# A change to a kernel

A Trainium2 kernel in raw Bass. Each change is traced through the code before it is run; then its result is given, and at the end why.

## The inputs

From the reference program:

~~~python
kernel_name = 'mk_xattn_seq_d2_seqx_r4_9b0c7c'
~~~

The reference program's inputs, by name, type and shape:

~~~text
x: float32 [16, 256, 256]
ctx_1024: float32 [16, 77, 256]
mask_BxS_ff1: float32 [16, 256]
L0_xattn_sa_wq: float32 [256, 256]
L0_xattn_sa_wk: float32 [256, 256]
L0_xattn_sa_wv: float32 [256, 256]
L0_xattn_sa_wo: float32 [256, 256]
L0_xattn_ca_wq: float32 [256, 256]
L0_xattn_ca_wk: float32 [256, 256]
L0_xattn_ca_wv: float32 [256, 256]
L0_xattn_ca_wo: float32 [256, 256]
L0_xattn_ff_w1: float32 [1024, 256]
L0_xattn_ff_b1: float32 [1024]
L0_xattn_ff_w2: float32 [256, 1024]
L0_xattn_ff_b2: float32 [256]
L0_xattn_ln1_g: float32 [256]
L0_xattn_ln1_b: float32 [256]
L0_xattn_ln2_g: float32 [256]
L0_xattn_ln2_b: float32 [256]
L0_xattn_ln3_g: float32 [256]
L0_xattn_ln3_b: float32 [256]
L1_xattn_Wq: float32 [256, 256]
L1_xattn_bq: float32 [256]
L1_xattn_Wk: float32 [256, 256]
L1_xattn_bk: float32 [256]
L1_xattn_Wv: float32 [256, 256]
L1_xattn_bv: float32 [256]
L1_xattn_Wg: float32 [512, 256]
L1_xattn_bg: float32 [256]
~~~

## The kernel

This version passes the check below. Parts that the changes do not touch are left out, as marked.

~~~python
from contextlib import ExitStack
import concourse.bass as bass
from concourse import mybir
F32 = mybir.dt.float32
F32R = mybir.dt.float32r
BF16 = mybir.dt.bfloat16
I32 = mybir.dt.int32
ACT = mybir.ActivationFunctionType
ALU = mybir.AluOpType
AX = mybir.AxisListType
P = 128
B = 16
S = 256
SC = 77
D = 256
H = 16
DH = D // H
F = 1024
KT = D // P
QT = S // P
# ... lines 21 to 27 left out
TINY = 1e-30
ROOT_BITS, ROOT_SLOPE, ROOT_SHIFT = float(0x5F1FFFF9), -0.703952253, 2.38924456 * 0.703952253
TERMS = [(0, 0), (0, 1), (0, 2), (1, 0), (1, 1), (2, 0)]
# ... lines 31 to 37 stand in the diff
SCE = SC + 1
def f32(ap):
    return ap.bitcast(F32)
def atleast(eng, s, v):
    if not (isinstance(v, int) and v <= 0):
        eng.wait_ge(s, v)
class Sems:
    def __init__(self, nc):
        self.nc, self.held, self.n = nc, [], 0
    def stage(self, fn, *args, **kw):
        made = fn(self.nc, *args, **kw)
# ... lines 49 to 56 left out
def placed(nc, ctx, t, name, shape, ty):
    t.place[name] = -(-nc.sbuf_base // 32) * 32
    return ctx.enter_context(nc.sbuf_tensor(name, shape, ty))
def mm3(pe, out, a, b, kts, start=True, stop=True):
    last = None
    seq = [(kt, x, y) for kt in kts for x, y in ((0, 0), (1, 0), (0, 1))]
    for n, (kt, x, y) in enumerate(seq):
        last = pe.matmul(out, a(x, kt), b(y, kt), start=start and n == 0, stop=stop and n == len(seq) - 1)
    return last
def causal_head(nc, ctx, t):
    sb = lambda n, s, ty: placed(nc, ctx, t, "a_" + n, s, ty)
    t.xh = [sb(f"xh{i}", [P, KT, S], F32R) for i in range(2)]
    t.xl = [sb(f"xl{i}", [P, KT, S], F32R) for i in range(2)]
    t.parts = [sb(f"parts{i}", [P, 2, 3, KT, S], BF16) for i in range(2)]
    t.rest = sb("rest", [P, 2 * KT, S], F32)
# ... lines 72 to 78 stand in the diff
        for i in range(n):
            yield slice(row + i, row + n * DH, n), term, i
        row += n * DH
def context_products(nc, ctx, sem, t, a, sw, d):
    sb = lambda n, s, ty: ctx.enter_context(nc.sbuf_tensor("x_" + n, s, ty))
    ps = lambda n: ctx.enter_context(nc.psum_tensor("x_" + n, [P, 512], F32))
    A = lambda n: a["L0_xattn_" + n]
    NC = len(CCH)
# ... lines 87 to 99 left out
    parts = sb("parts", [P, 3, B, KT, SC], BF16)
    rest = [sb(f"rest{i}", [P, 512], F32) for i in range(2)]
# ... lines 102 to 107 left out
    colv = sb("colv", [P, 4], F32)
    bgr, bvr = sb("bgr", [1, D], F32), sb("bvr", [1, D], F32)
    rowf, row = sb("rowf", [1, 2 * D], F32), sb("row", [1, 2, 2 * D], F32R)
    cb0 = sb("cb0", [1, 1], F32)
    at_res = lambda n, s, ty, words: nc.alloc_sbuf_tensor_at("x_" + n, s, ty, offset=t.place["res"] + 4 * words)
# ... lines 113 to 118 stand in the diff
             "wqgh", "wqgl", "vec", "colv", "rowa", "rowb", "rowh", "rowl", "cb", "cbf", "cbh", "cbl", "vv", "vvc", "vs", "vsc")
    (s_pads, s_ch, s_cl, s_wh, s_wl, s_k, s_kp1, s_kr, s_kp2, s_kp3, s_wkq, s_wkqh, s_wkql, s_a, s_ah, s_al, s_w2, s_w2h, s_w2l, s_wqg,
     s_wqgh, s_wqgl, s_vec, s_colv, s_rowa, s_rowb, s_rowh, s_rowl, s_cb, s_cbf, s_cbh, s_cbl, s_vv, s_vvc, s_vs,
     s_vsc) = (sem("x_" + n) for n in names)
    k_stored, a_stored, g_stored, row_stored, cb_stored = (sem("x_stored_" + n) for n in ("k", "a", "g", "row", "cb"))
    split = [("cwk", cwk[0][:], cwk[1][:], 1.0), ("swq", sw[0][0][:], sw[0][1][:], SCALE), ("swk", sw[1][0][:], sw[1][1][:], 1.0),
             ("cwv", cwv[0][:], cwv[1][:], 1.0), ("wv", wvv[0][:, :, 0:D], wvv[1][:, :, 0:D], 1.0), ("swv", sw[2][0][:], sw[2][1][:], 1.0),
             ("swo", sw[3][0][:], sw[3][1][:], 1.0)]
    lay = lambda w: w.rearrange("(k p) c -> p k c", p=P)
    two = lambda v: v[:].rearrange("p (k s) -> p k s", k=KT)
    byb = lambda v, c0, cn: v[:, c0:c0 + cn].rearrange("p (b s) -> p b s", s=SC)
    with nc.Block() as block:
        @block.sync
        def _(sp):
            src = a["ctxT"].rearrange("(k p) c -> p k c", p=P)
            sp.dma_start(raw["wkT"], lay(a["WkT"])).then_inc(w_loaded["wkT"], 16)
            for i, (c0, cn) in enumerate(CCH):
                sp.dma_start(cf[:, :, c0:c0 + cn], src[:, :, c0:c0 + cn]).then_inc(c_loaded[i], 16)
            for n, w in (("cwv", A("ca_wv")), ("wv", a["L1_xattn_Wv"]), ("wg1", a["L1_xattn_Wg"][0:D, :]), ("swq", A("sa_wq")),
                         ("swk", A("sa_wk")), ("swv", A("sa_wv")), ("swo", A("sa_wo"))):
                sp.dma_start(raw[n], lay(w)).then_inc(w_loaded[n], 16)
            for i in range(2):
                sp.dma_start(t.x[i][:], a["xT"][i].rearrange("(k p) s -> p k s", p=P)).then_inc(t.x_loaded[i], 16)
            for n, v in t.rows.items():
                sp.dma_start(v[:], A(n).partition_broadcast(P)).then_inc(small, 16)
            for n, v in t.cols.items():
                sp.dma_start(v[:], a[n + "_col"]).then_inc(small, 16)
# ... lines 146 to 152 stand in the diff
            for rows, term, i in stack_rows():
                sp.dma_start(t.first_stack[0][rows].rearrange("r h s -> r (h s)"),
                             t.parts[0][:, 0, term].rearrange("p k s -> p (k s)")).then_inc(t.stacked[0], 16)
                sp.dma_start(t.first_stack[1][rows].rearrange("r h s -> r (h s)"),
                             t.parts[0][:, 1, i].rearrange("p k s -> p (k s)")).then_inc(t.stacked[0], 16)
            sp.wait_ge(s_rowl, 1)
            sp.dma_start(d.row, f32(row[:].rearrange("o x c -> o (x c)"))).then_inc(row_stored, 16)
            sp.wait_ge(s_cbl, NC)
            sp.wait_ge(s_pads, 2)
            sp.dma_start(d.cb, f32(cb[:].rearrange("o b x s -> o (b x s)"))).then_inc(cb_stored, 16)
            sp.wait_ge(s_wqgl, 1)
# ... lines 164 to 174 left out
        def _(pe):
            mt = nc.tensor.matmul
            def plain(out, a_, b_, start=True, stop=True):
                for kt in range(KT):
                    last = mt(out, a_(kt), b_(kt), start=start and kt == 0, stop=stop and kt == KT - 1, skip_group_check=True)
                return last
            def square(f, left, right):
                for ot in range(KT):
                    last = plain(fps[f][:, ot * D:(ot + 1) * D], lambda kt: raw[left][:, kt, ot * P:(ot + 1) * P], lambda kt: raw[right][:, kt, :])
                return last
# ... lines 185 to 193 stand in the diff
                if n == 0:
                    pe.wait_ge(s_wl, 1)
                if ot == 0:
                    pe.wait_ge(s_cl, c + 1)
# ... lines 198 to 203 stand in the diff
                plain(vec[:, ot:ot + 1], lambda kt: raw["wqT"][:, kt, ot * P:(ot + 1) * P], lambda kt: bk[:, kt:kt + 1])
                plain(vec[:, 2 + ot:3 + ot], lambda kt: raw["wkT"][:, kt, ot * P:(ot + 1) * P], lambda kt: bq[:, kt:kt + 1])
            plain(vec[0:1, 4:5], lambda kt: bq[:, kt:kt + 1], lambda kt: bk[:, kt:kt + 1])
            pe.wait_ge(w_loaded["wg1"], 16)
            plain(vec[0:1, D:2 * D], lambda kt: bv[:, kt:kt + 1], lambda kt: raw["wg2"][:, kt, :], stop=False)
# ... lines 209 to 220 stand in the diff
            for n in range(KT * NC):
                ot, c = divmod(n, NC)
                c0, cn = CCH[c]
                if n == NC:
                    project_qk(1)
                if n < 2:
                    pe.wait_ge(s_kr, KT * NC - 1 + n)
                atleast(pe, s_al, n - 1)
                mm3(nc.tensor, kps[n % 2][:, 0:cn], lambda x, kt: wkq[x][:, kt, ot * P:(ot + 1) * P],
                    lambda y, kt: (ch, cl)[y][:, kt, c0:c0 + cn], range(KT)).then_inc(s_a, 1)
            pe.wait_ge(s_colv, 1)
            for c, (c0, cn) in enumerate(CCH):
                if c < 2:
                    pe.wait_ge(s_al, KT * NC - 1 + c)
                atleast(pe, s_cbf, c - 1)
                plain(kps[c % 2][0:1, 0:cn], lambda kt: colv[:, 2 + kt:3 + kt], lambda kt: cf[:, kt, c0:c0 + cn]).then_inc(s_cb, 1)
# ... lines 237 to 251 stand in the diff
                act.dma_start(raw[n], lay(w)).then_inc(w_loaded[n], 16)
            act.dma_start(bgr[:], a["L1_xattn_bg"].unsqueeze(0)).then_inc(small, 16)
            act.dma_start(bvr[:], a["L1_xattn_bv"].unsqueeze(0)).then_inc(small, 16)
            def weight_high(i):
                n, hi, lo, s = split[i]
# ... lines 257 to 268 stand in the diff
                act.wait_ge(c_loaded[c], 16)
                nc.scalar.activation(ch[:, :, c0:c0 + cn], cf[:, :, c0:c0 + cn], ACT.Copy).then_inc(s_ch, 1)
            for n in range(KT * NC):
                ot, c = divmod(n, NC)
                c0, cn = CCH[c]
                act.wait_ge(s_k, n + 1)
                nc.scalar.activation(parts[:, 0, c0 // SC:(c0 + cn) // SC, ot, :], byb(kps[n % 2], 0, cn), ACT.Copy).then_inc(s_kp1, 1)
                act.wait_ge(s_kr, n + 1)
                nc.scalar.activation(parts[:, 1, c0 // SC:(c0 + cn) // SC, ot, :], byb(rest[n % 2], 0, cn), ACT.Copy).then_inc(s_kp2, 1)
# ... lines 278 to 282 left out
            nc.scalar.activation(wkq[0][:], two(fps[0]), ACT.Copy, scale=SCALE).then_inc(s_wkqh, 1)
            act.wait_ge(s_w2, 1)
            nc.scalar.activation(wvv[0][:, :, D:2 * D], two(fps[1]), ACT.Copy).then_inc(s_w2h, 1)
# ... lines 286 to 290 left out
            for n in range(KT * NC):
                ot, c = divmod(n, NC)
                c0, cn = CCH[c]
                act.wait_ge(s_a, n + 1)
                nc.scalar.activation(fold[:, c0 // SC:(c0 + cn) // SC, 0, ot, 0:SC], byb(kps[n % 2], 0, cn), ACT.Identity,
                                     bias=colv[:, ot:ot + 1]).then_inc(s_ah, 1)
                if n == NC:
                    part_one(1)
            act.wait_ge(s_cb, NC)
            for c, (c0, cn) in enumerate(CCH):
                act.wait_ge(s_cbf, c + 1)
                nc.scalar.activation(cb[:, c0 // SC:(c0 + cn) // SC, 0, 0:SC], byb(cbf, c0, cn), ACT.Copy).then_inc(s_cbh, 1)
            act.wait_ge(s_rowb, 1)
            nc.scalar.activation(row[:, 0, :], rowf[:], ACT.Copy).then_inc(s_rowh, 1)
            act.wait_ge(s_wqg, 1)
            nc.scalar.activation(wqg[:, 0, :, :], two(fps[0]), ACT.Copy).then_inc(s_wqgh, 1)
            for i in range(NTOK):
                r = rows_of(i)
                act.wait_ge(s_vv, i + 1)
                atleast(act, t.value_stored[i % NRING], 16 * 2 * (i // NRING))
# ... lines 311 to 316 stand in the diff
                    act.dma_start(d.fold.rearrange("p b x -> p (b x)"), f32(fold[:].rearrange("p b x k s -> p (b x k s)"))).then_inc(a_stored, 16)
        @block.vector
        def _(dve):
            def weight_low(i):
                n, hi, lo, s = split[i]
                dve.wait_ge(s_wh, i + 1)
                nc.vector.scalar_tensor_tensor(lo, raw[n], s, f32(hi), ALU.mult, ALU.subtract).then_inc(s_wl, 1)
            nc.vector.memset(t.first_stack[1][KS:KX].bitcast(F32), PAIR_OF_ONES)
            weight_low(0)
            for c, (c0, cn) in enumerate(CCH):
                dve.wait_ge(s_ch, c + 1)
                nc.vector.tensor_tensor(cl[:, :, c0:c0 + cn], cf[:, :, c0:c0 + cn], f32(ch[:, :, c0:c0 + cn]), ALU.subtract).then_inc(s_cl, 1)
            for n in range(KT * NC):
                ot, c = divmod(n, NC)
# ... lines 331 to 333 left out
                nc.vector.tensor_tensor(byb(rest[n % 2], 0, cn), byb(kps[n % 2], 0, cn), parts[:, 0, c0 // SC:(c0 + cn) // SC, ot, :],
                                        ALU.subtract).then_inc(s_kr, 1)
# ... lines 336 to 338 left out
            nc.vector.scalar_tensor_tensor(wkq[1][:], two(fps[0]), SCALE, f32(wkq[0][:]), ALU.mult, ALU.subtract).then_inc(s_wkql, 1)
            dve.wait_ge(s_vec, 1)
            nc.vector.tensor_scalar(colv[:, 0:2], vec[:, 0:2], SCALE, None, ALU.mult)
            nc.vector.tensor_scalar(cb0[:], vec[0:1, 4:5], 1.0, None, ALU.mult)
            nc.vector.tensor_scalar(colv[:, 2:4], vec[:, 2:4], 1.0, None, ALU.mult).then_inc(s_colv, 1)
            nc.vector.tensor_copy(rowf[:, 0:D], bvr[:])
            nc.vector.tensor_tensor(rowf[:, D:2 * D], vec[0:1, D:2 * D], bgr[:], ALU.add).then_inc(s_rowb, 1)
            dve.wait_ge(s_w2h, 1)
            nc.vector.tensor_tensor(wvv[1][:, :, D:2 * D], two(fps[1]), f32(wvv[0][:, :, D:2 * D]), ALU.subtract).then_inc(s_w2l, 1)
            weight_low(3)
            weight_low(4)
            def remainder(c):
# ... lines 351 to 357 stand in the diff
                ot, c = divmod(n, NC)
                c0, cn = CCH[c]
                dve.wait_ge(s_ah, n + 1)
                nc.vector.scalar_tensor_tensor(fold[:, c0 // SC:(c0 + cn) // SC, 1, ot, 0:SC], byb(kps[n % 2], 0, cn), colv[:, ot:ot + 1],
                                               f32(fold[:, c0 // SC:(c0 + cn) // SC, 0, ot, 0:SC]), ALU.add, ALU.subtract).then_inc(s_al, 1)
                if n == NC:
                    remainder(1)
            for c, (c0, cn) in enumerate(CCH):
                dve.wait_ge(s_cb, c + 1)
                nc.vector.tensor_scalar(cbf[:, c0:c0 + cn], kps[c % 2][0:1, 0:cn], cb0[:], SCALE, ALU.add, ALU.mult).then_inc(s_cbf, 1)
            for c, (c0, cn) in enumerate(CCH):
                dve.wait_ge(s_cbh, c + 1)
                nc.vector.tensor_tensor(cb[:, c0 // SC:(c0 + cn) // SC, 1, 0:SC], byb(cbf, c0, cn), f32(cb[:, c0 // SC:(c0 + cn) // SC, 0, 0:SC]),
                                        ALU.subtract).then_inc(s_cbl, 1)
            dve.wait_ge(s_rowh, 1)
            nc.vector.tensor_tensor(row[:, 1, :], rowf[:], f32(row[:, 0, :]), ALU.subtract).then_inc(s_rowl, 1)
            dve.wait_ge(s_wqgh, 1)
            nc.vector.tensor_tensor(wqg[:, 1, :, :], two(fps[0]), f32(wqg[:, 0, :, :]), ALU.subtract).then_inc(s_wqgl, 1)
            for i in range(NTOK):
                r = rows_of(i)
                dve.wait_ge(s_vs, i + 1)
                atleast(dve, t.value_stored[i % NRING], 16 * 2 * (i // NRING))
# ... lines 380 to 385 stand in the diff
            nc.gpsimd.memset(t.ident[:], 0.0).then_inc(const_zeroed, 1)
            nc.gpsimd.memset(t.identb[:], 0.0).then_inc(const_zeroed, 1)
# ... lines 388 to 391 left out
                                        pattern=[[-1, P]], channel_multiplier=1).then_inc(const_made, 1)
            nc.gpsimd.affine_select(out=t.maskb[:], in_=t.maskb[:], compare_op=ALU.is_ge, fill=MASK, base=0,
# ... lines 394 to 400 stand in the diff
                pool.wait_ge(s_kp2, n + 1)
                nc.gpsimd.tensor_tensor(parts[:, 2, c0 // SC:(c0 + cn) // SC, ot, :], byb(rest[n % 2], 0, cn),
                                        parts[:, 1, c0 // SC:(c0 + cn) // SC, ot, :], ALU.subtract).then_inc(s_kp3, 1)
                if n == 4:
# ... lines 405 to 415 stand in the diff
            part_two(1)
# ... lines 417 to 422 stand in the diff
    U, V, VS = 12, 8, 6
    NU = U * B
    NPT, NVP, NPX, NHID = 6, 4, 4, 3
# ... lines 426 to 431 left out
    xh, xl, parts, rest = t.xh, t.xl, t.parts, t.rest
    sq, sk = ([first] + [sb(f"{n}{i}", [KX, H, S], BF16) for i in range(1, NSTK)] for first, n in zip(t.first_stack, ("sq", "sk")))
    vpad = [sb(f"vpad{i}", [P, QT, H, 2 * DH], F32) for i in range(NVP)]
# ... lines 435 to 439 left out
    on = [sb(f"on{i}", [P, 8, 2, DH], F32) for i in range(2)]
    o = [sb(f"o{i}", [P, KT, S], F32) for i in range(2)]
    oh, ol = sb("oh", [P, KT, S], F32R), sb("ol", [P, KT, S], F32R)
    stat, stat2, stat3 = (sb(n, [P, 6], F32) for n in ("stat", "stat2", "stat3"))
    v2, y2, q2, w2_ = (sb(n, [P, QT], F32)[:] for n in ("var2", "root2", "prod2", "dev2"))
    rstd2 = sb("rstd2", [P, NT], F32)
    sps = [ps(f"s{i}", 512) for i in range(2)]
    pair = [ps(f"pair{i}", 1024) for i in range(2)]
    stps, avps = [v[:, 0:512] for v in pair], [v[:, 512:1024] for v in pair]
    misc = ps("misc", 1024)
    bank0, bank1 = misc[:, 0:512], misc[:, 512:1024]
    at = lambda n, s, ty, place, off=0: nc.alloc_sbuf_tensor_at("c_" + n, s, ty, offset=t.place[place] + off)
    half = H * S
    z1, z2 = (at(n, [P, QT, D], F32, x) for n, x in (("z1", "x0"), ("z2", "x1")))
    skx = [v[:].rearrange("p h s -> p (h s)")[:, 0:H * SC].rearrange("p (h s) -> p h s", h=H) for v in sk]
    vc = [v[0:SC, 0] for v in vpad]
    cxh, cxl = at("xh", [P, KT, S], F32R, "a_xh0"), at("xl", [P, KT, S], F32R, "a_xl0")
    fxh = [at("fxh0", [P, KT, S], F32R, "a_xh1"), at("fxh1", [P, KT, S], F32R, "a_pT4")]
    fxl = [at("fxl0", [P, KT, S], F32R, "a_xl1"), at("fxl1", [P, KT, S], F32R, "a_pT5")]
    cparts = [at(f"parts{i}", [P, 3, KT, S], BF16, f"a_parts{i}") for i in range(2)]
    crest = at("rest", [P, KT, S], F32, "a_rest")
# ... lines 461 to 495 left out
    sc, pt = sps[0], bank1
    turned_rows = lambda c: bank1 if c < LONE_H else bank0
    xo = lambda c: pair[0] if c < LONE_XO else pair[(c - LONE_XO + 1) % 2]
    stacks_dead = lambda eng, i: eng.wait_ge(c_st, V * (B - NSTK + i + 1))
    x_loaded = t.x_loaded
    res_loaded = [sem("res_loaded") for _ in range(2)]
    stacked = t.stacked
# ... lines 503 to 512 stand in the diff
    c_shifted = [sem("c_shift_rows") for _ in range(2)]
    c_wh, c_wl = sem("c_weight_high"), sem("c_weight_low")
    names = ("z", "zr", "h", "ht", "xh", "xl", "q", "p1", "r1", "p2", "p3", "score", "max", "mt", "mh", "ml", "scoreT", "exp",
# ... lines 516 to 523 left out
    names = ("nmr", "half", "onef", "one", "pad", "z", "zg", "h", "ht", "xh", "xl", "sc", "max", "exp", "rec", "p", "pt", "pth", "ptl",
# ... lines 525 to 527 left out
    real = lambda b: 0 <= b < B
    two = lambda v: v[:].rearrange("p (k s) -> p k s", k=KT)
# ... lines 530 to 573 left out
    with nc.Block() as block:
        @block.sync
        def _(sp):
            def load_x(c):
                atleast(sp, s_xl, c - 1)
                sp.dma_start(x[c % 2][:], xT_dram[c].rearrange("(k p) s -> p k s", p=P)).then_inc(x_loaded[c % 2], 16)
            def load_stacks(c):
                sp.wait_ge(s_p3, c + 1)
                atleast(sp, s_st, U * (c - NSTK + 1))
                q, k, done = sq[c % NSTK], sk[c % NSTK], stacked[c % NSTK]
                src = parts[c % 2]
                for rows, term, i in stack_rows():
                    sp.dma_start(q[rows].rearrange("r h s -> r (h s)"), src[:, 0, term].rearrange("p k s -> p (k s)")).then_inc(done, 16)
                    sp.dma_start(k[rows].rearrange("r h s -> r (h s)"), src[:, 1, i].rearrange("p k s -> p (k s)")).then_inc(done, 16)
            def load_keys(c):
                if c < NSTK:
                    sp.wait_ge(s_st, U * (B - NSTK + c + 1))
                atleast(sp, c_st, V * (c - NSTK + 1))
                row = 0
                for n in (3, 2, 1):
                    for term in range(n):
                        sp.dma_start(skx[c % NSTK][row + term:row + n * DH:n].rearrange("r h s -> r (h s)"),
                                     d.kc[:, term, c].rearrange("(d e) x -> d e x", d=DH)).then_inc(c_stacked[c % NSTK], 16)
                    row += n * DH
            def load_values(c):
                if c < NSTK:
                    sp.wait_ge(s_av, 4 * (B - NSTK + c + 1))
                atleast(sp, c_av, 4 * (c - NSTK + 1))
                sp.dma_start(vc[c % NSTK][:, :, 0:DH], d.vc[c * SC:(c + 1) * SC].rearrange("s (h d) -> s h d", d=DH)).then_inc(c_stacked[c % NSTK], 16)
# ... lines 603 to 606 left out
            def load_queries(c):
                sp.wait_ge(c_p3, c + 1)
                row = 0
                for term, n in ((0, 3), (1, 2), (2, 1)):
                    for i in range(n):
# ... lines 612 to 618 stand in the diff
                if real(n + 2):
                    if n + 2 >= EARLY:
                        load_stacks(n + 2)
# ... lines 622 to 666 left out
        def _(pe):
            mt = nc.tensor.matmul
            def scores(g):
# ... lines 670 to 673 left out
                if u == 0:
                    pe.wait_ge(stacked[c % NSTK], 16 * 12 * (c // NSTK + 1))
# ... lines 676 to 682 left out
                last.then_inc(s_s, 1)
            def turn_max(c):
                if not real(c):
                    return
                pe.wait_ge(s_max, U * (c + 1))
                pe.wait_ge(s_vev, min(c + 3, B))
                atleast(pe, c_xl, c - (B - 4))
                nc.tensor.transpose(bank0[:, 0:P], nm[c % 2][:], t.ident[:]).then_inc(s_mt, 1)
            def scores_turned(g):
# ... lines 692 to 704 left out
                last.then_inc(s_st, 1)
            def values(rr):
# ... lines 707 to 710 left out
                if rr == 0:
                    pe.wait_ge(v_ones, NVP)
                pe.wait_ge(s_sel, 3 * rr + 3)
                if r == 0:
                    pe.wait_ge(s_vev, c + 1)
# ... lines 716 to 724 left out
                last.then_inc(s_av, 1)
            def project_qk(c, i):
                if not real(c) or c < EARLY:
                    return
                if i == 0:
                    pe.wait_ge(s_xl, c + 1)
                    atleast(pe, s_vev, c)
                    atleast(pe, s_ml, c - 2)
                if i == 2:
                    pe.wait_ge(s_r1, 2 * c)
                    atleast(pe, s_res, c - 5)
                w, ot = divmod(i, 2)
                last = mm3(nc.tensor, misc[:, i * S:(i + 1) * S], lambda a, kt: (wq, wk)[w][a][:, kt, ot * P:(ot + 1) * P],
                           lambda a, kt: (xh, xl)[a][c % 2][:, kt, :], range(KT))
# ... lines 739 to 750 stand in the diff
                    last.then_inc(s_v, 1)
            def project_out(c, qt):
                if not real(c):
                    return
                if qt == 0:
                    pe.wait_ge(s_ol, c + 1)
                    pe.wait_ge(s_r1, 2 * min(c + 6, B))
# ... lines 758 to 760 left out
                last = mm3(nc.tensor, bank1[:, qt * D:(qt + 1) * D], lambda a, kt: (oh, ol)[a][:, kt, qt * P:(qt + 1) * P],
# ... lines 762 to 779 left out
            def turn_h(c):
# ... lines 781 to 783 left out
                if c == 0:
                    pe.wait_ge(s_vev, B)
                pe.wait_ge(s_ml, min(B - 3 + c, B))
# ... lines 787 to 805 left out
            def project_q(c):
# ... lines 807 to 810 left out
                if c == 0:
                    pe.wait_ge(s_r1, 2 * B)
                    pe.wait_ge(s_wl, 2)
# ... lines 814 to 818 left out
            def cross_scores(c, u):
# ... lines 820 to 825 left out
                if n == 0:
                    pe.wait_ge(s_max, NU - 1)
# ... lines 828 to 839 left out
            def cross_scores_turned(g):
# ... lines 841 to 843 left out
                if g == 0:
                    pe.wait_ge(s_exp, NU - 1)
# ... lines 846 to 853 left out
            def cross_values(rr):
# ... lines 855 to 859 left out
                if rr == 0:
                    pe.wait_ge(s_tr, 2 * B - 1)
# ... lines 862 to 877 left out
            def up_tile(n):
# ... lines 879 to 881 left out
                if n == 0:
                    pe.wait_ge(c_wl, 2 * KT)
                    pe.wait_ge(s_exp, NU)
                    pe.wait_ge(s_tr, 2 * B)
# ... lines 886 to 1014 left out
        def _(act):
            def x_high(c):
                if not real(c):
                    return
                act.wait_ge(x_loaded[c % 2], 16 * (c // 2 + 1))
                atleast(act, s_v, c - 1)
                nc.scalar.activation(xh[c % 2][:], x[c % 2][:], ACT.Copy).then_inc(s_xh, 1)
            def part_one(c, w):
                if not real(c) or c < EARLY:
                    return
                act.wait_ge(s_qk, 2 * c + w + 1)
                if c >= 2 and w == 0:
                    act.wait_ge(stacked[(c - 2) % NSTK], 16 * 12 * ((c - 2) // NSTK + 1))
                nc.scalar.activation(parts[c % 2][:, w, 0, :, :], two((bank0, bank1)[w]), ACT.Copy).then_inc(s_p1, 1)
            def spread_v(c):
                if not real(c):
# ... lines 1031 to 1037 stand in the diff
                    return
                act.wait_ge(s_mt, c + 1)
                atleast(act, shifted[c % 2], 16 * (c // 2))
                nc.scalar.activation(mT[c % 2][0:2 * H], bank0[0:2 * H, 0:P], ACT.Copy).then_inc(s_mh, 1)
            def shift_rows(c):
                if not real(c):
                    return
                act.wait_ge(s_ml, c + 1)
                act.dma_start(sq[c % NSTK][KS:KX].rearrange("r h s -> r (h s)"), mT[c % 2][:]).then_inc(shifted[c % 2], 16)
            def exps(g):
                if not real(g // U):
                    return
                act.wait_ge(s_st, g + 1)
                atleast(act, s_av, (g - NPT) // 3 + 1)
                nc.scalar.activation(pT[g % NPT][:], stps[g % 2][:], ACT.Exp).then_inc(s_exp, 1)
            def o_high(c):
# ... lines 1054 to 1057 left out
                nc.scalar.activation(oh[:], o[c % 2][:], ACT.Copy).then_inc(s_oh, 1)
            def next_weight_high(i):
                act.wait_ge(raw_loaded, 16 * 2)
                nc.scalar.activation(t.next_split[i][0][:], t.next_weights[i][0][:], ACT.Copy, scale=t.next_scale[i]).then_inc(s_wh, 1)
            def causal_slot(n, s):
# ... lines 1063 to 1067 left out
                if s == 2:
                    o_high(n - 3)
                if s in (5, 7):
# ... lines 1071 to 1077 stand in the diff
            def centred_scale(c, z, done, before, rstd):
                if not real(c):
                    return
                act.wait_ge(before, QT * (c + 1))
                for qt in range(QT):
                    last = nc.scalar.activation(z[:, qt, :], z[:, qt, :], ACT.Copy, scale=rstd[:, QT * c + qt:QT * c + qt + 1])
                last.then_inc(done, 1)
            def cross_x_high(c):
# ... lines 1086 to 1088 left out
                if c == 0:
                    act.wait_ge(s_v, B - 1)
                atleast(act, c_q, c)
                nc.scalar.activation(cxh[:], two(hy), ACT.Copy).then_inc(c_xh, 1)
            def fx_high(c):
# ... lines 1094 to 1096 left out
                if c == 0:
                    act.wait_ge(s_v, B)
                    act.wait_ge(s_av, 4 * B)
                atleast(act, c_up, FT * (c - 1))
                nc.scalar.activation(fxh[c % 2][:], two(hy), ACT.Copy).then_inc(c_fxh, 1)
            def cross_part_one(c):
# ... lines 1103 to 1105 left out
                if c < 2:
                    act.wait_ge(stacked[(c + 2) % NSTK], 16 * 12 * (B // NSTK))
                if c >= 2:
                    act.wait_ge(c_stacked[(c - 2) % NSTK], 16 * 13 * ((c - 2) // NSTK + 1))
                nc.scalar.activation(cparts[c % 2][:, 0, :, :], two(qm), ACT.Copy).then_inc(c_p1, 1)
            def cross_part_two(c):
# ... lines 1112 to 1114 left out
                nc.scalar.activation(cparts[c % 2][:, 1, :, :], crest[:], ACT.Copy).then_inc(c_p2, 1)
            def cross_shift_high(c):
# ... lines 1117 to 1122 left out
                nc.scalar.activation(mT[c % 2][0:2 * H], qm[0:2 * H, 0:P], ACT.Copy).then_inc(c_mh, 1)
# ... lines 1124 to 1128 left out
            def cross_exps(g):
# ... lines 1130 to 1132 left out
                if g < NPX:
                    act.wait_ge(s_av, (NU - NPT + g) // 3 + 1)
                atleast(act, c_av, (g - NPX) // 2 + 1)
                nc.scalar.activation(pT[g % NPX][0:SC], st_ps[0:SC, :], ACT.Exp).then_inc(c_exp, 1)
            def cross_o_high(c):
# ... lines 1138 to 1143 left out
                nc.scalar.activation(oh[:], o[0][:], ACT.Copy).then_inc(c_oh, 1)
            def weight_high(i):
                src, w, hi, lo = pieces[i]
                act.wait_ge(c_loaded[w], 16)
                if i == 0:
                    act.wait_ge(s_v, B)
                if i == 2 * KT:
                    act.wait_ge(s_av, 4 * B)
                nc.scalar.activation(hi, src, ACT.Copy).then_inc(c_wh, 1)
# ... lines 1153 to 1181 left out
            def gated_one():
                act.wait_ge(g_onef, 1)
                nc.scalar.activation(one[:], onef[:], ACT.Copy).then_inc(g_one, 1)
# ... lines 1185 to 1195 left out
            def gated_x_high(c):
# ... lines 1197 to 1202 left out
                nc.scalar.activation(gxh[c % 3][:], two(turned_rows(c)), ACT.Copy).then_inc(g_xh, 1)
# ... lines 1204 to 1214 left out
            def p_high(c):
# ... lines 1216 to 1219 left out
                nc.scalar.activation(pth[:], pt[0:SCE, 0:S].rearrange("p (q s) -> p q s", q=QT), ACT.Copy).then_inc(g_pth, 1)
# ... lines 1221 to 1226 left out
            def value_high(c):
# ... lines 1228 to 1232 left out
                nc.scalar.activation(gvv[c % ND][0:SC, 0, :], raw_vv[c % ND][:], ACT.Copy).then_inc(g_vh, 1)
# ... lines 1234 to 1256 left out
        def _(dve):
            def maxes(g):
# ... lines 1259 to 1262 left out
                dve.wait_ge(s_s, g + 1)
                if u == 0:
                    atleast(dve, s_mt, c - 1)
                nc.vector.tensor_reduce(nm[c % 2][:, QT * heads[0] + qt:QT * heads[-1] + qt + 1:QT],
                                        sps[g % 2][:].rearrange("p (h k) -> p h k", h=len(heads)),
                                        AX.X, ALU.max, negate=True).then_inc(s_max, 1)
            def shift_low(c):
                if not real(c):
                    return
                dve.wait_ge(s_mh, c + 1)
                nc.vector.tensor_tensor(mT[c % 2][2 * H:4 * H], bank0[0:2 * H, 0:P], mT[c % 2][0:2 * H], ALU.subtract).then_inc(s_ml, 1)
            def remainder(c, w):
                if not real(c) or c < EARLY:
                    return
                dve.wait_ge(s_p1, 2 * c + w + 1)
                if w == 0:
                    atleast(dve, s_p3, c)
                nc.vector.tensor_tensor(rest[:, w * KT:(w + 1) * KT, :], two((bank0, bank1)[w]), parts[c % 2][:, w, 0, :, :],
                                        ALU.subtract).then_inc(s_r1, 1)
# ... lines 1282 to 1553 left out
            def gated_x_low(c):
# ... lines 1555 to 1557 left out
                nc.vector.tensor_tensor(gxl[c % 3][:], two(turned_rows(c)), f32(gxh[c % 3][:]), ALU.subtract).then_inc(g_xl, 1)
            def p_low(c):
# ... lines 1560 to 1562 left out
                nc.vector.tensor_tensor(ptl[:], pt[0:SCE, 0:S].rearrange("p (q s) -> p q s", q=QT), f32(pth[:]), ALU.subtract).then_inc(g_ptl, 1)
# ... lines 1564 to 1618 left out
        def _(pool):
            def x_low(c):
                if not real(c):
                    return
                pool.wait_ge(s_xh, c + 1)
                atleast(pool, s_v, c - 1)
                nc.gpsimd.tensor_tensor(xl[c % 2][:], x[c % 2][:], f32(xh[c % 2][:]), ALU.subtract).then_inc(s_xl, 1)
            def part_two(c):
                if not real(c) or c < EARLY:
                    return
                pool.wait_ge(s_r1, 2 * (c + 1))
                nc.gpsimd.tensor_copy(parts[c % 2][:, :, 1, :, :], rest[:].rearrange("p (w k) s -> p w k s", w=2)).then_inc(s_p2, 1)
            def part_three(c):
                if not real(c) or c < EARLY:
                    return
                pool.wait_ge(s_p2, c + 1)
                nc.gpsimd.tensor_tensor(parts[c % 2][:, :, 2, :, :], rest[:].rearrange("p (w k) s -> p w k s", w=2),
                                        parts[c % 2][:, :, 1, :, :], ALU.subtract).then_inc(s_p3, 1)
            def causal(g):
# ... lines 1638 to 1641 left out
                pool.wait_ge(s_exp, g + 1)
                v = pT[g % NPT][:].rearrange("p (h q) -> p h q", h=len(heads))[:, :, 0:P]
                nc.gpsimd.affine_select(out=v, in_=v, compare_op=ALU.is_ge, fill=0.0, base=0,
                                        pattern=[[0, len(heads)], [1, P]], channel_multiplier=-1).then_inc(s_sel, 1)
            def scale(c, j):
                if not real(c):
                    return
                pool.wait_ge(s_rc, 2 * c + j + 1)
                atleast(pool, s_nt, 2 * (c - 1) + j + 1)
                nc.gpsimd.tensor_tensor(on[j][:], tr[j][:].rearrange("p (o q r) -> p q o r", o=2, r=32)[:, :, :, 0:DH],
                                        rc[j][:].rearrange("p (o q) -> p q o", o=2).unsqueeze(3).broadcast_to([P, 8, 2, DH]),
                                        ALU.mult).then_inc(s_on, 1)
            def o_low(c):
# ... lines 1655 to 1657 left out
                atleast(pool, s_y, c)
                nc.gpsimd.tensor_tensor(ol[:], o[c % 2][:], f32(oh[:]), ALU.subtract).then_inc(s_ol, 1)
            def causal_slot(n, s):
# ... lines 1661 to 1667 stand in the diff
                if s == 3:
                    o_low(n - 3)
                if s == 6:
                    scale(n - 2, 0)
                if s == 8:
                    part_two(n + 2)
                if s == 9:
                    part_three(n + 2)
# ... lines 1676 to 1693 left out
            def cross_part_three(c):
# ... lines 1695 to 1697 left out
                nc.gpsimd.tensor_tensor(cparts[c % 2][:, 2, :, :], crest[:], cparts[c % 2][:, 1, :, :], ALU.subtract).then_inc(c_p3, 1)
# ... lines 1699 to 1709 left out
            def cross_o_low(c):
# ... lines 1711 to 1716 left out
                nc.gpsimd.tensor_tensor(ol[:], o[0][:], f32(oh[:]), ALU.subtract).then_inc(c_ol, 1)
            def hidden_low(n):
# ... lines 1719 to 1725 left out
                nc.gpsimd.tensor_tensor(hl(m), hid[n % NHID][:], f32(hh(m)), ALU.subtract).then_inc(c_hl, 1)
# ... lines 1727 to 1753 left out
            def value_low(c):
# ... lines 1755 to 1757 left out
                nc.gpsimd.tensor_tensor(gvv[c % ND][0:SC, 1, :], raw_vv[c % ND][:], f32(gvv[c % ND][0:SC, 0, :]), ALU.subtract).then_inc(g_vl, 1)
# ... lines 1759 to 1801 left out
def program(nc, a, out):
    with ExitStack() as whole:
# ... lines 1804 to 1807 left out
        def sb(name, shape, dt, ctx=whole):
# ... lines 1809 to 1825 left out
        with ExitStack() as mid:
            t.next_split = [[sb(f"{n}{i}", [P, KT, D], F32R, mid) for i in range(2)] for n in ("ca_wq", "ca_wo")]
            t.next_scale = (SCALE, 1.0)
            with ExitStack() as ctx:
                t.identb, t.maskb = sb("identb", [P, P], BF16, ctx), sb("maskb", [P, G, P], BF16, ctx)
                sw = [[sb(f"{n}{i}", [P, KT, D], F32R, ctx) for i in range(2)] for n in ("swq", "swk", "swv", "swo")]
                t.x = [sb(f"x{i}", [P, KT, S], F32, ctx) for i in range(2)]
                t.value_stored = [whole.enter_context(nc.semaphore(f"value_stored_{i}")) for i in range(4)]
                t.x_loaded = [whole.enter_context(nc.semaphore(f"x_first_{i}")) for i in range(2)]
                t.next_weights = [(sb("raw_" + n, [P, KT, D], F32, ctx), A(n).rearrange("(k p) c -> p k c", p=P)) for n in ("ca_wq", "ca_wo")]
                causal_head(nc, ctx, t)
                with ExitStack() as st:
                    run(context_products, st, sem, t, a, sw, d)
                run(causal_cross_feed_gated, ctx, sem, t, *sw, a["x"].rearrange("b (q p) d -> b p q d", p=P), a["xT"],
# ... lines 1840 to 1870 left out
~~~

## The check

Each version is built for the chip and then run in the instruction-level simulator with its race detector on. The run must end, and the outputs must be finite and agree with the reference within bounds. A version can fail by a data race, a semaphore race, a deadlock, NaN or inf, wrong values, a read of memory that it has not written, or a refusal by the build. The simulator fills memory that was never written with NaN and refuses most reads of bytes that still belong to an earlier tile.

## Change 1, to the kernel above

~~~diff
--- before.py
+++ after.py
@@ -31,7 +31,7 @@
 NTERM = len(TERMS)
 KS = NTERM * DH
 KX = KS + 2
-NSTK, EARLY = 4, 2
+NSTK, EARLY = 4, 3
 PAIR_OF_ONES = 1.0 + 0x3F80 / 2.0 ** 23
 CB = 6
 CCH = [(c * SC, min(CB, B - c) * SC) for c in range(0, B, CB)]
@@ -72,7 +72,7 @@
     t.first_stack = [sb(n, [KX, H, S], BF16) for n in ("sq0", "sk0")]
     made = lambda n: ctx.enter_context(nc.semaphore("a_" + n))
     t.stacked = [made(f"stacked{i}") for i in range(NSTK)]
-    t.s_xh, t.s_xl, t.s_qk, t.s_p1, t.s_r1, t.s_p2, t.s_p3 = (made(n) for n in ("xh", "xl", "qk", "p1", "r1", "p2", "p3"))
+    t.s_xh, t.s_xl, t.s_qk, t.s_p1, t.s_r1, t.s_p2, t.s_p3, t.s_v = (made(n) for n in ("xh", "xl", "qk", "p1", "r1", "p2", "p3", "v"))
 def stack_rows():
     row = 0
     for term, n in ((0, 3), (1, 2), (2, 1)):
@@ -113,6 +113,7 @@
     cbf, cb = at_res("cbf", [1, CT], F32, KT * CT + KT * D), at_res("cb", [1, B, 2, SCE], F32R, 0)
     kps, tps, fps = [ps(f"k{i}") for i in range(2)], [ps(f"t{i}") for i in range(2)], [ps(f"f{i}") for i in range(2)]
     vps, vec = ps("v"), ps("vec")
+    qk_ps = lambda c: tps if c < 2 else kps
     w_loaded = {n: sem("xw_" + n) for n in raw}
     small, c_loaded = sem("x_small"), [sem("x_ctx") for _ in range(NC)]
     names = ("pads", "ch", "cl", "wh", "wl", "k", "kp1", "kr", "kp2", "kp3", "wkq", "wkqh", "wkql", "a", "ah", "al", "w2", "w2h", "w2l", "wqg",
@@ -146,7 +147,7 @@
             sp.dma_start(t.mask[:], a["maskT"]).then_inc(small, 16)
             sp.wait_ge(s_kp3, KT * NC)
             sp.dma_start(d.kc.rearrange("p t b x -> p (t b x)"), parts[:].rearrange("p t b k s -> p (t b k s)")).then_inc(k_stored, 16)
-            sp.wait_ge(t.s_xl, EARLY)
+            sp.wait_ge(t.s_xl, 2)
             for c in (2, 3):
                 sp.dma_start(t.x[c % 2][:], a["xT"][c].rearrange("(k p) s -> p k s", p=P)).then_inc(t.x_loaded[c % 2], 16)
             sp.wait_ge(t.s_p3, 1)
@@ -185,9 +186,6 @@
             pe.wait_ge(w_loaded["wkT"], 16)
             pe.wait_ge(w_loaded["wqT"], 16)
             square(0, "wkT", "wqT").then_inc(s_wkq, 1)
-            pe.wait_ge(w_loaded["wvT"], 16)
-            pe.wait_ge(w_loaded["wg2"], 16)
-            square(1, "wvT", "wg2").then_inc(s_w2, 1)
             for n in range(KT * NC):
                 ot, c = divmod(n, NC)
                 c0, cn = CCH[c]
@@ -198,6 +196,9 @@
                 atleast(pe, s_kr, n - 1)
                 mm3(nc.tensor, kps[n % 2][:, 0:cn], lambda x, kt: cwk[x][:, kt, ot * P:(ot + 1) * P],
                     lambda y, kt: (ch, cl)[y][:, kt, c0:c0 + cn], range(KT)).then_inc(s_k, 1)
+            pe.wait_ge(w_loaded["wvT"], 16)
+            pe.wait_ge(w_loaded["wg2"], 16)
+            square(1, "wvT", "wg2").then_inc(s_w2, 1)
             pe.wait_ge(small, 16 * (len(t.rows) + len(t.cols) + 1 + 2))
             bq, bk, bv = t.cols["bq"], t.cols["bk"], t.cols["bv"]
             for ot in range(KT):
@@ -209,12 +210,25 @@
             plain(vec[0:1, D:2 * D], lambda kt: bq[:, kt:kt + 1], lambda kt: raw["wg1"][:, kt, :], start=False).then_inc(s_vec, 1)
             def project_qk(c):
                 pe.wait_ge(t.s_xl, c + 1)
-                atleast(pe, t.s_r1, 2 * c)
+                if c < 2:
+                    atleast(pe, t.s_r1, 2 * c)
+                else:
+                    pe.wait_ge(s_cbf, NC)
                 for i in range(2 * KT):
                     w, ot = divmod(i, KT)
-                    last = mm3(nc.tensor, tps[w][:, ot * S:(ot + 1) * S], lambda x, kt: sw[w][x][:, kt, ot * P:(ot + 1) * P],
-                               lambda y, kt: (t.xh, t.xl)[y][c][:, kt, :], range(KT))
+                    last = mm3(nc.tensor, qk_ps(c)[w][:, ot * S:(ot + 1) * S], lambda x, kt: sw[w][x][:, kt, ot * P:(ot + 1) * P],
+                               lambda y, kt: (t.xh, t.xl)[y][c % 2][:, kt, :], range(KT))
                 last.then_inc(t.s_qk, 2)
+            def project_v(c):
+                if c == 0:
+                    pe.wait_ge(s_wl, 6)
+                    pe.wait_ge(s_wqgl, 1)
+                if c == 1:
+                    pe.wait_ge(s_rowb, 1)
+                for st in range(QT):
+                    last = mm3(nc.tensor, (fps[0], vec)[c][:, st * D:(st + 1) * D], lambda x, kt: (t.xh, t.xl)[x][c][:, kt, st * P:(st + 1) * P],
+                               lambda y, kt: sw[2][y][:, kt, :], range(KT))
+                last.then_inc(t.s_v, 1)
             pe.wait_ge(s_wl, 3)
             project_qk(0)
             pe.wait_ge(s_wkql, 1)
@@ -237,15 +251,20 @@
             square(0, "wqT", "wg1").then_inc(s_wqg, 1)
             pe.wait_ge(s_w2l, 1)
             pe.wait_ge(s_wl, 5)
-            pe.wait_ge(t.s_r1, 2 * EARLY)
+            pe.wait_ge(t.s_r1, 2 * 2)
             for i in range(NTOK):
                 r = rows_of(i)
                 tok = slice(i * P, i * P + r)
+                if i == 2:
+                    project_v(0)
+                if i == 5:
+                    project_qk(2)
                 atleast(pe, s_vvc, i - 1)
                 mm3(nc.tensor, tps[i % 2][0:r, :], lambda x, kt: (ch, cl)[x][:, kt, tok], lambda y, kt: wvv[y][:, kt, :], range(KT)).then_inc(s_vv, 1)
                 atleast(pe, s_vsc, i)
                 mm3(nc.tensor, vps[0:r, 0:D], lambda x, kt: (ch, cl)[x][:, kt, tok], lambda y, kt: cwv[y][:, kt, :],
                     range(KT)).then_inc(s_vs, 1)
+            project_v(1)
         @block.scalar
         def _(act):
             for n, w in (("wqT", a["WqT"]), ("cwk", A("ca_wk")), ("wvT", a["WvT"]), ("wg2", a["L1_xattn_Wg"][D:2 * D, :])):
@@ -257,12 +276,15 @@
                 act.wait_ge(w_loaded[n], 16)
                 nc.scalar.activation(hi, raw[n], ACT.Copy, scale=s).then_inc(s_wh, 1)
             def x_high(c):
-                act.wait_ge(t.x_loaded[c], 16)
-                nc.scalar.activation(t.xh[c][:], t.x[c][:], ACT.Copy).then_inc(t.s_xh, 1)
+                act.wait_ge(t.x_loaded[c % 2], 16 * (c // 2 + 1))
+                atleast(act, t.s_v, c - 1)
+                nc.scalar.activation(t.xh[c % 2][:], t.x[c % 2][:], ACT.Copy).then_inc(t.s_xh, 1)
             def part_one(c):
                 act.wait_ge(t.s_qk, 2 * (c + 1))
+                if c == 2:
+                    act.wait_ge(t.stacked[0], 16 * 12)
                 for w in range(2):
-                    last = nc.scalar.activation(t.parts[c][:, w, 0, :, :], two(tps[w]), ACT.Copy)
+                    last = nc.scalar.activation(t.parts[c % 2][:, w, 0, :, :], two(qk_ps(c)[w]), ACT.Copy)
                 last.then_inc(t.s_p1, 2)
             weight_high(0)
             for c, (c0, cn) in enumerate(CCH):
@@ -311,6 +333,10 @@
                 nc.scalar.activation(vv[i % NRING][0:r], tps[i % 2][0:r, :], ACT.Copy).then_inc(s_vvc, 1)
                 if 5 + i < len(split):
                     weight_high(5 + i)
+                if i == 3:
+                    x_high(2)
+                if i == 5:
+                    part_one(2)
                 if i == 1:
                     act.wait_ge(s_al, KT * NC)
                     act.wait_ge(s_pads, 1)
@@ -351,7 +377,7 @@
                 dve.wait_ge(t.s_p1, 2 * (c + 1))
                 atleast(dve, t.s_p3, c)
                 for w in range(2):
-                    last = nc.vector.tensor_tensor(t.rest[:, w * KT:(w + 1) * KT, :], two(tps[w]), t.parts[c][:, w, 0, :, :], ALU.subtract)
+                    last = nc.vector.tensor_tensor(t.rest[:, w * KT:(w + 1) * KT, :], two(qk_ps(c)[w]), t.parts[c % 2][:, w, 0, :, :], ALU.subtract)
                 last.then_inc(t.s_r1, 2)
             remainder(0)
             for n in range(KT * NC):
@@ -380,6 +406,8 @@
                 nc.vector.tensor_copy(vs[i % NRING][0:r], vps[0:r, 0:D]).then_inc(s_vsc, 1)
                 if 5 + i < len(split):
                     weight_low(5 + i)
+                if i == 5:
+                    remainder(2)
         @block.gpsimd
         def _(pool):
             nc.gpsimd.memset(f32(fold[:, :, :, :, SC:SCE]), 0.0).then_inc(s_pads, 1)
@@ -394,7 +422,8 @@
                                     pattern=[[0, G], [-1, P]], channel_multiplier=1).then_inc(const_made, 1)
             def x_low(c):
                 pool.wait_ge(t.s_xh, c + 1)
-                nc.gpsimd.tensor_tensor(t.xl[c][:], t.x[c][:], f32(t.xh[c][:]), ALU.subtract).then_inc(t.s_xl, 1)
+                atleast(pool, t.s_v, c - 1)
+                nc.gpsimd.tensor_tensor(t.xl[c % 2][:], t.x[c % 2][:], f32(t.xh[c % 2][:]), ALU.subtract).then_inc(t.s_xl, 1)
             for n in range(KT * NC):
                 ot, c = divmod(n, NC)
                 c0, cn = CCH[c]
@@ -405,11 +434,11 @@
                     x_low(0)
             def part_two(c):
                 pool.wait_ge(t.s_r1, 2 * (c + 1))
-                nc.gpsimd.tensor_copy(t.parts[c][:, :, 1, :, :], t.rest[:].rearrange("p (w k) s -> p w k s", w=2)).then_inc(t.s_p2, 1)
+                nc.gpsimd.tensor_copy(t.parts[c % 2][:, :, 1, :, :], t.rest[:].rearrange("p (w k) s -> p w k s", w=2)).then_inc(t.s_p2, 1)
             def part_three(c):
                 pool.wait_ge(t.s_p2, c + 1)
-                nc.gpsimd.tensor_tensor(t.parts[c][:, :, 2, :, :], t.rest[:].rearrange("p (w k) s -> p w k s", w=2),
-                                        t.parts[c][:, :, 1, :, :], ALU.subtract).then_inc(t.s_p3, 1)
+                nc.gpsimd.tensor_tensor(t.parts[c % 2][:, :, 2, :, :], t.rest[:].rearrange("p (w k) s -> p w k s", w=2),
+                                        t.parts[c % 2][:, :, 1, :, :], ALU.subtract).then_inc(t.s_p3, 1)
             x_low(1)
             part_two(0)
             part_three(0)
@@ -417,6 +446,9 @@
             part_three(1)
             pool.wait_ge(s_cb, NC)
             nc.gpsimd.memset(f32(cb[:, :, :, SC:SCE]), 0.0).then_inc(s_pads, 1)
+            x_low(2)
+            part_two(2)
+            part_three(2)
 def causal_cross_feed_gated(nc, ctx, sem, t, wq, wk, wv, wo, x_dram, xT_dram, b1, b2, ln1, ln2, ln3, d, w1_dram, w2_dram, out):
     sb = lambda n, s, ty: placed(nc, ctx, t, "a_" + n, s, ty)
     ps = lambda n, c: ctx.enter_context(nc.psum_tensor("a_" + n, [P, c], F32))
@@ -503,10 +535,10 @@
     shifted = [sem("shift_rows") for _ in range(2)]
     raw_loaded = sem("a_next_weights")
     nm_made, sk_ones, v_ones = sem("a_max_zeroed"), sem("a_stack_ones"), sem("a_value_ones")
-    s_xh, s_xl, s_qk, s_p1, s_r1, s_p2, s_p3 = t.s_xh, t.s_xl, t.s_qk, t.s_p1, t.s_r1, t.s_p2, t.s_p3
-    names = ("v", "vev", "score", "max", "mt", "mh", "ml", "scoreT", "exp", "sel",
+    s_xh, s_xl, s_qk, s_p1, s_r1, s_p2, s_p3, s_v = t.s_xh, t.s_xl, t.s_qk, t.s_p1, t.s_r1, t.s_p2, t.s_p3, t.s_v
+    names = ("vev", "score", "max", "mt", "mh", "ml", "scoreT", "exp", "sel",
              "av", "tr", "rc", "on", "nt", "oh", "ol", "y", "res", "stat", "agg", "wh", "wl", "root")
-    (s_v, s_vev, s_s, s_max, s_mt, s_mh, s_ml, s_st, s_exp, s_sel, s_av, s_tr, s_rc,
+    (s_vev, s_s, s_max, s_mt, s_mh, s_ml, s_st, s_exp, s_sel, s_av, s_tr, s_rc,
      s_on, s_nt, s_oh, s_ol, s_y, s_res, s_stat, s_agg, s_wh, s_wl, s_root) = (sem("a_" + n) for n in names)
     c_loaded = [sem("feed_weights") for _ in range(4)]
     c_stacked = [sem("c_stacked") for _ in range(NSTK)]
@@ -612,7 +644,8 @@
                         sp.dma_start(sq[c % NSTK][row + i:row + n * DH:n].rearrange("r h s -> r (h s)"),
                                      cparts[c % 2][:, term].rearrange("p k s -> p (k s)")).then_inc(c_stacked[c % NSTK], 16)
                     row += n * DH
-            load_stacks(1)
+            for c in range(1, EARLY):
+                load_stacks(c)
             for n in range(-2, B):
                 if n >= 0 and real(n + 4):
                     load_x(n + 4)
@@ -739,12 +772,10 @@
                 if ot == 1:
                     last.then_inc(s_qk, 1)
             def project_v(c, kt_):
-                if not real(c):
+                if not real(c) or c < 2:
                     return
                 if kt_ == 0:
                     pe.wait_ge(s_r1, 2 * c + 1)
-                    if c < EARLY:
-                        atleast(pe, s_vev, c)
                 last = mm3(nc.tensor, bank0[:, kt_ * D:(kt_ + 1) * D], lambda a, kt: (xh, xl)[a][c % 2][:, kt, kt_ * P:(kt_ + 1) * P],
                            lambda a, kt: wv[a][:, kt, :], range(KT))
                 if kt_ == 1:
@@ -1031,7 +1062,8 @@
                     return
                 act.wait_ge(s_v, c + 1)
                 atleast(act, s_av, 4 * (c - NVP + 1))
-                nc.scalar.activation(vpad[c % NVP][:, :, :, 0:DH], bank0.rearrange("p (k h d) -> p k h d", k=QT, d=DH),
+                made = (stps[1], bank1)[c] if c < 2 else bank0
+                nc.scalar.activation(vpad[c % NVP][:, :, :, 0:DH], made.rearrange("p (k h d) -> p k h d", k=QT, d=DH),
                                      ACT.Copy).then_inc(s_vev, 1)
             def shift_high(c):
                 if not real(c):
@@ -1071,7 +1103,7 @@
                     part_one(n + 2, s // 7)
                 if n == 10 and s in (4, 10):
                     next_weight_high(s // 10)
-                if s == 9 and n >= -1:
+                if s == 9 and n + 3 >= EARLY:
                     x_high(n + 3)
                 if s == 11:
                     spread_v(n + 2)
@@ -1661,7 +1693,7 @@
                 causal(U * n + s - SEL_LAG)
                 if s == 0:
                     scale(n - 3, 1)
-                    if n >= 0:
+                    if n + 2 >= EARLY:
                         x_low(n + 2)
                 if n == -1 and 3 <= s < 3 + NVP:
                     nc.gpsimd.memset(vpad[s - 3][:, :, :, DH:2 * DH], 1.0).then_inc(v_ones, 1)
~~~

### Trace

1. Diff, in order.
- `EARLY` goes from 2 to 3. `s_v` moves into `causal_head`. `qk_ps(c)` picks `tps` or `kps`.
- SP waits the literal `s_xl >= 2` before it loads x 2 and 3.
- `square(1)` (`fps[1]`, `s_w2`) moves behind the k loop.
- `project_qk` takes c=2 and `c % 2` operands. New `project_v(0)` writes `fps[0]`, and `project_v(1)` writes `vec`.
- Calls are placed in the NTOK loop: `project_v(0)` at i=2, `project_qk(2)` at i=5, `project_v(1)` after the loop.
- ACT, DVE and Pool gain `x_high(2)`, `part_one(2)`, `remainder(2)`, `x_low(2)`, `part_two(2)`, `part_three(2)`.
- The second stage loads stacks 1 and 2 first, skips `project_v` below 2, reads V 0 and 1 from `stps[1]` and `bank1`, and shifts the `x_high`/`x_low` guards.

2. Moved `square(1)`. Does ACT need `s_w2` early? ACT runs the whole k loop (`s_kp1`, `s_kp2`) and the `wkq` copy before `act.wait_ge(s_w2, 1)`, and the PE k loop waits only on `s_wl`, `s_cl` and `s_kr`. No cycle arises. `raw["wg2"]` is read even later by the `vec` row. The declaration of `raw` is left out. The printed loads of raw tensors carry no reuse waits.

3. `project_v(0)` at PE i=2. It waits `s_wl >= 6`; weight_low 5 is issued by DVE at i=0 after `s_vs >= 1`, which PE produced at i=0, and its high half by ACT at i=0 after `s_vv >= 1`. Both lie behind PE work already issued. Split index 5 is `swv`, that is `sw[2]`, the operand read. `s_wqgl >= 1` follows the last DVE read of `fps[0]`, and DVE waited `s_wqgh` for the ACT read. Nothing printed writes `fps[0]` afterwards.

4. x 2. SP loads x[0] after `s_xl >= 2`; x_low(0) had waited `s_xh`, so both readers finished. `x_high(2)` waits `x_loaded[0] >= 32` and `s_v >= 1`. PE order puts qk(0) before v(0), so xh[0] is free. `x_low(2)` waits `s_xh >= 3` and `s_v >= 1`. Pool reaches it after `s_cb` and the second pad memset, so SP's `s_pads >= 2` is not held behind it.

5. `project_qk(2)` at PE i=5 waits `s_xl >= 3` and `s_cbf >= NC`. Could this hang? ACT issues x_high(2) at i=3 after `s_vv >= 4`, and PE issued vv(3) before i=5. ACT i=4 and i=5 wait value stores of tokens 0 and 1, which SP can issue: its earlier waits (among them `s_p3 >= 1`, `s_rowl`, `s_cbl`, `s_pads`, `s_wqgl`) precede the new work. The final `kps` reads are the cbf ones, counted by `s_cbf`; earlier ACT reads are behind `s_ah`, which DVE awaited. `kps` is therefore free.

6. Parts for c=2. The increment of 2 makes `s_qk` 6. `part_one(2)` waits 6 and `stacked[0] >= 192`; `stack_rows` gives 3+2+1=6 rows sets, two DMAs each, 12*16=192. Parts[0] is no longer read by DMA. `remainder(2)` waits `s_p1 >= 6` and `s_p3 >= 2`, protecting `rest`. Pool waits `s_r1 >= 6`, then `s_p2 >= 3`. DVE blocks in remainder(2) only after the vs(5) copy, so PE can issue vv(6) and vs(6), of which vs(6) needs `s_vsc >= 6`. The chain ends.

7. `project_v(1)` waits `s_rowb >= 1`, the increment of the last `vec` reader in DVE order. xh[1] and xl[1] still hold c=1, since x_high(3) is in the next stage. Is the accumulation legal? Each half starts with its own start flag after the other is finished. The Trainium skill's PSUM page says a start clears bits over the whole bank but not data, so the first finished half survives.

8. Bank identity. First stage allocates k0,k1,t0,t1,f0,f1,v,vec as banks 0 to 7. Second stage: s0,s1 = 0,1; pair0 = 2,3; pair1 = 4,5; misc = 6,7. `stps[1]` is bank 4 = `fps[0]`; `bank1` is bank 7 = `vec`. The rearrange width, QT*D = 512 fp32, fills a bank. The bytes were written by matmul under the old names and are read under new ones. PSUM is physical storage, and the skill's PSUM page says nothing resets its data between kernels; whether the simulator resets it at allocation is not shown. This is the one open dependency.

9. Who overwrites those banks before `spread_v`? For bank 7, first writer is `project_qk(3)` i=2; PE passed `s_vev >= 3` at i=0. `project_out` comes later still. For bank 4, g=1 of the turned scores needs the shifted maxima; `turn_max(0)` waits `s_vev >= min(3, B)`, which includes both spreads. The guards of `scores_turned` itself are left out, but the row shift depends on `turn_max`.

10. `project_v(2)`: waits `s_r1 >= 5`, already 6. It writes bank 6, whose former use was `vps` in the previous block, drained by the vs copies that the stores needed. xh[0] and xl[0] hold c=2. The removed `s_vev` wait covered c<2, when all V shared bank0; now bank0 has no predecessor here. `s_v` becomes 3, consistent with `spread_v(2)`.

11. Guards in the second stage. `x_high(n+3)` starts at n=0 with c=3: waits `x_loaded[1] >= 32` and `s_v >= 2`, both met. `x_low(n+2)` starts at n=1 with c=3. `load_x(4)` at n=0 waits `s_xl >= 3`, which is after both x[0] readers. Indices are neither repeated nor skipped.

12. Stacks. `load_stacks(1)` and `(2)` wait `s_p3` 2 and 3, both reached; the `s_st` bounds are non-positive. The loop then starts at c=3 for n=1. `part_one(3)` waits `stacked[1] >= 192` and `part_one(4)` waits `stacked[2] >= 192`. `remainder(3)` waits `s_p3 >= 3`. `project_qk(3)` waits `s_xl >= 4` and `s_r1 >= 6`. All counters continue from the carried values.

13. Weighing. Every new wait has a reachable producer, and every overwritten tile has a counted reader. Riskiest access: `spread_v(0)` and `spread_v(1)` reading PSUM carried between blocks under another tensor's name. The bank arithmetic and the `s_vev >= 3` waits close it physically; a name-based simulator check would make it a stale read. A pass is the forecast.

Verdict before the run: it passes the check (chance of passing: 71 in 100).

### Result

The version read memory that it had not written, or went out of bounds.

~~~text
RuntimeError: Attempt to read data for psum tensor a_pair1 (id: 12) accessed memory that's potentially conflicting with
  - x_f0 (line 84, 
~~~

## Why change 1 failed

Another version passed the same check. Against the failing version:

~~~diff
--- before.py
+++ after.py
@@ -72,6 +72,7 @@
     t.first_stack = [sb(n, [KX, H, S], BF16) for n in ("sq0", "sk0")]
     made = lambda n: ctx.enter_context(nc.semaphore("a_" + n))
     t.stacked = [made(f"stacked{i}") for i in range(NSTK)]
+    t.pair1, t.misc = (ctx.enter_context(nc.psum_tensor("a_" + n, [P, 1024], F32)) for n in ("pair1", "misc"))
     t.s_xh, t.s_xl, t.s_qk, t.s_p1, t.s_r1, t.s_p2, t.s_p3, t.s_v = (made(n) for n in ("xh", "xl", "qk", "p1", "r1", "p2", "p3", "v"))
 def stack_rows():
     row = 0
@@ -111,8 +112,8 @@
     cb0 = sb("cb0", [1, 1], F32)
     at_res = lambda n, s, ty, words: nc.alloc_sbuf_tensor_at("x_" + n, s, ty, offset=t.place["res"] + 4 * words)
     cbf, cb = at_res("cbf", [1, CT], F32, KT * CT + KT * D), at_res("cb", [1, B, 2, SCE], F32R, 0)
-    kps, tps, fps = [ps(f"k{i}") for i in range(2)], [ps(f"t{i}") for i in range(2)], [ps(f"f{i}") for i in range(2)]
-    vps, vec = ps("v"), ps("vec")
+    kps, tps, fps = [ps(f"k{i}") for i in range(2)], [ps(f"t{i}") for i in range(2)], [t.pair1[:, 512 * i:512 * (i + 1)] for i in range(2)]
+    vps, vec = t.misc[:, 0:512], t.misc[:, 512:1024]
     qk_ps = lambda c: tps if c < 2 else kps
     w_loaded = {n: sem("xw_" + n) for n in raw}
     small, c_loaded = sem("x_small"), [sem("x_ctx") for _ in range(NC)]
@@ -126,7 +127,7 @@
              ("cwv", cwv[0][:], cwv[1][:], 1.0), ("wv", wvv[0][:, :, 0:D], wvv[1][:, :, 0:D], 1.0), ("swv", sw[2][0][:], sw[2][1][:], 1.0),
              ("swo", sw[3][0][:], sw[3][1][:], 1.0)]
     lay = lambda w: w.rearrange("(k p) c -> p k c", p=P)
-    two = lambda v: v[:].rearrange("p (k s) -> p k s", k=KT)
+    two = lambda v: v[:, 0:KT * S].rearrange("p (k s) -> p k s", k=KT)
     byb = lambda v, c0, cn: v[:, c0:c0 + cn].rearrange("p (b s) -> p b s", s=SC)
     with nc.Block() as block:
         @block.sync
@@ -476,9 +477,9 @@
     v2, y2, q2, w2_ = (sb(n, [P, QT], F32)[:] for n in ("var2", "root2", "prod2", "dev2"))
     rstd2 = sb("rstd2", [P, NT], F32)
     sps = [ps(f"s{i}", 512) for i in range(2)]
-    pair = [ps(f"pair{i}", 1024) for i in range(2)]
+    pair = [ps("pair0", 1024), t.pair1]
     stps, avps = [v[:, 0:512] for v in pair], [v[:, 512:1024] for v in pair]
-    misc = ps("misc", 1024)
+    misc = t.misc
     bank0, bank1 = misc[:, 0:512], misc[:, 512:1024]
     at = lambda n, s, ty, place, off=0: nc.alloc_sbuf_tensor_at("c_" + n, s, ty, offset=t.place[place] + off)
     half = H * S
~~~

The message reports a read through `a_pair1` of bytes that still belong to `x_f0`. `project_v(0)` writes `(fps[0], vec)[c]`, so c=0 goes to the tensor `x_f0` in the first block. The later block's `spread_v(0)` reads `made = (stps[1], bank1)[c] if c < 2 else bank0`, and `stps[1]` is `pair[1][:, 0:512]`, a new tensor. In allocation order k0, k1, t0, t1 take banks 0 to 3 and f0 takes bank 4. s0 and s1 take 0 and 1, pair0 takes 2 and 3, pair1 takes 4 and 5. The bytes coincide but the owner does not.

The message does not name the instruction; `spread_v(0)` is the likely one, since it is the only printed read of `stps[1]` that expects data written before the block. `spread_v(1)` has the same fault, with `x_vec` behind `bank1`.

The rule comes from the stated check and the message. The repair allocates `t.pair1` and `t.misc` once in `causal_head`, makes `fps`, `vps` and `vec` slices of them, and reuses them as `pair[1]` and `misc`. Writer and reader then share a tensor, a cure by the checker's rule.

On a chip the read should be sound: `act.wait_ge(s_v, c + 1)` orders it, and the Trainium skill's PSUM page says nothing resets data within a process. No chip run shows this.

The trace in hindsight. Step 8 went wrong. It found the exact pair, "`stps[1]` is bank 4 = `fps[0]`", then asked whether "the simulator resets it at allocation" and called that not shown. Reset was the wrong question. The stated check already "refuses most reads of bytes that still belong to an earlier tile", and the printed code gives `ps(f"f{i}")` in `context_products` and `ps(f"pair{i}", 1024)` in `causal_cross_feed_gated` as separate tensors, with no write through `stps[1]` before `spread_v(0)`.

Step 13 then let physical bank arithmetic and `s_vev` waits close the access. Those waits only guard against a later overwrite; they say nothing of who wrote the bytes under the reader's name. It named the stale-read outcome and still forecast a pass.

The counts rechecked in steps 6 and 9 hold: 12 DMAs of 16 give 192, `s_qk` reaches 6, and `turn_max(0)` waits `s_vev` of 3.

To carry over. When a change carries PSUM data from one allocation scope to the next, check that writer and reader use the same tensor, not only the same bank. This checker refuses the read even where addresses and semaphores are right.
